# A change to a kernel

A Trainium2 kernel in raw Bass for eight cores. Each change is traced through the code before it is run; then its result is given, and at the end why.

## The inputs

From the reference program:

~~~python
kernel_name = 'mk_seq_preln_d1_jaxref_1024_f5beac'
def setup_inputs(seed: int = 0):
    np.random.seed(seed)
    _w = jnp.asarray
    def _L0_attn_setup():
        import jax, jax.numpy as jnp
        import numpy as np
        HEADS = 16
        key = jax.random.key(seed)
        k0, k1, k2, k3 = jax.random.split(key, 4)
        B, S, E, D = (4, 2048, 1024, 64)
        return {'x': jax.random.normal(k0, (B, S, E), dtype=jnp.float32), 'Wq': jax.random.normal(k1, (E, D), dtype=jnp.float32) * E ** (-0.5), 'Wk': jax.random.normal(k2, (E, D), dtype=jnp.float32) * E ** (-0.5), 'Wv': jax.random.normal(k3, (E, D), dtype=jnp.float32) * E ** (-0.5)}
    _L0_attn_in = _L0_attn_setup()
    def _L0_ffn_setup():
        import jax, jax.numpy as jnp
        import numpy as np
        DIM = 1024
        def _reference_tuple_inner(x, W_r, W_k, W_v, mu_r, mu_k):
            B, T, C = x.shape
            x_prev = jnp.concatenate([jnp.zeros((B, 1, C), x.dtype), x[:, :-1, :]], axis=1)
            xr = mu_r * x + (1.0 - mu_r) * x_prev
            xk = mu_k * x + (1.0 - mu_k) * x_prev
            r = jax.nn.sigmoid(jnp.einsum('btc,dc->btd', xr, W_r))
            k = jnp.einsum('btc,dc->btd', xk, W_k)
            k_act = jnp.square(jax.nn.relu(k))
            out = r * jnp.einsum('btc,dc->btd', k_act, W_v)
            new_state = x[:, -1, :]
            return (out, new_state)
        key = jax.random.key(seed)
        ks = jax.random.split(key, 6)
        B, T, C = (8, 2048, DIM)
        x = jax.random.normal(ks[0], (B, T, C), dtype=jnp.float32)
        s = 1.0 / np.sqrt(C)
        W_r = jax.random.uniform(ks[1], (C, C), jnp.float32, -s, s)
        W_k = jax.random.uniform(ks[2], (C, C), jnp.float32, -s, s)
        W_v = jax.random.uniform(ks[3], (C, C), jnp.float32, -s, s)
        mu_r = jax.random.uniform(ks[4], (C,), jnp.float32)
        mu_k = jax.random.uniform(ks[5], (C,), jnp.float32)
        return {'x': x, 'W_r': W_r, 'W_k': W_k, 'W_v': W_v, 'mu_r': mu_r, 'mu_k': mu_k}
    _L0_ffn_in = _L0_ffn_setup()
    _d = {
        "L0_attn_x": _L0_attn_in["x"],
        "L0_attn_Wq": _L0_attn_in["Wq"],
        "L0_attn_Wk": _L0_attn_in["Wk"],
        "L0_attn_Wv": _L0_attn_in["Wv"],
        "L0_ffn_W_r": _L0_ffn_in["W_r"],
        "L0_ffn_W_k": _L0_ffn_in["W_k"],
        "L0_ffn_W_v": _L0_ffn_in["W_v"],
        "L0_ffn_mu_r": _L0_ffn_in["mu_r"],
        "L0_ffn_mu_k": _L0_ffn_in["mu_k"],
    }
    _x0 = _d["L0_attn_x"]
    _d["L0_attn_x"] = jax.random.normal(jax.random.fold_in(jax.random.key(seed), 1), (4, 4096, 1024), dtype=_x0.dtype)
    del _x0
    return _d
~~~

## The kernel

This version passes the check below. Parts that the changes do not touch are left out, as marked.

~~~python
import numpy as np
from contextlib import ExitStack
import concourse.bass as bass
import concourse.mybir as mybir
from concourse.bass_utils import run_bass_kernel_spmd
F32 = mybir.dt.float32
BF16 = mybir.dt.bfloat16
AF = mybir.ActivationFunctionType
ALU = mybir.AluOpType
AX = mybir.AxisListType
S = 4096
C = 1024
D = 64
CT = 8
KT = 32
TT = 32
TOWN = 16
EPS = 1e-5
RC = 1.0 / C
NPT = 16
NA = 8
NF2 = 20
NB = 64
FBLK = [1, 2, 3, 0]
LN2SEQ = [3] + list(range(4, 16)) + [0, 1, 2]
LN2OUT = [3, 4, 5, 6, 7, 0, 1, 2] + list(range(8, 16))
_PROGRAM_CACHE = {}
def unit_order():
# ... lines 29 to 55 left out
def build_program():
    nc = bass.Bass("TRN2", target_bir_lowering=False)
    x_in = nc.dram_tensor("x_in", [S, C], F32, kind="ExternalInput").ap()
    wqk_in = nc.dram_tensor("wqk_in", [128, 8 * 128], F32, kind="ExternalInput").ap()
    wv_in = nc.dram_tensor("wv_in", [128, 8 * D], F32, kind="ExternalInput").ap()
    wr_in = nc.dram_tensor("wr_in", [128, 8 * C], F32, kind="ExternalInput").ap()
    wk_in = nc.dram_tensor("wk_in", [128, 8 * C], F32, kind="ExternalInput").ap()
    wv2_in = nc.dram_tensor("wv2_in", [128, 8 * C], F32, kind="ExternalInput").ap()
    mu_in = nc.dram_tensor("mu_in", [128, 16], F32, kind="ExternalInput").ap()
    xh_in = nc.dram_tensor("xh_in", [128, 8], F32, kind="ExternalInput").ap()
    hmask_in = nc.dram_tensor("hmask_in", [128, 1], F32, kind="ExternalInput").ap()
    idsw_in = nc.dram_tensor("idsw_in", [128, 256], F32, kind="ExternalInput").ap()
    y_out = nc.dram_tensor("y_out", [2048, C], F32, kind="ExternalOutput").ap()
    groups = unit_order()
    units = [u for g in groups for u in g]
    NU = len(units)
# ... lines 72 to 107 left out
    with ctx:
        idsw = e(nc.sbuf_tensor("idsw", [128, 256], BF16))
        mu = e(nc.sbuf_tensor("mu", [128, 16], F32))
        hmask = e(nc.sbuf_tensor("hmask", [128, 1], F32))
        xh = e(nc.sbuf_tensor("xh", [128, 8], F32))
        onesf = e(nc.sbuf_tensor("onesf", [128, 128], F32))
        mhalf = e(nc.sbuf_tensor("mhalf", [128, 2], F32))
        dumb = e(nc.sbuf_tensor("dumb", [128, 4], F32))
        bnst = e(nc.sbuf_tensor("bnst", [128, 4, 12], F32))
        ag = e(nc.sbuf_tensor("ag", [128, TT, 2], F32))
        nmean = e(nc.sbuf_tensor("nmean", [128, TT], F32))
        vpe = e(nc.sbuf_tensor("vpe", [128, TT], F32))
        rstd = e(nc.sbuf_tensor("rstd", [128, TT], F32))
        so = e(nc.sbuf_tensor("so", [128, TOWN], F32))
        sp = e(nc.sbuf_tensor("sp", [128, TOWN], F32))
        nmean2 = e(nc.sbuf_tensor("nmean2", [128, TOWN], F32))
        vpe2 = e(nc.sbuf_tensor("vpe2", [128, TOWN], F32))
        rstd2 = e(nc.sbuf_tensor("rstd2", [128, TOWN], F32))
        nmr2 = e(nc.sbuf_tensor("nmr2", [128, TOWN], F32))
        negm = e(nc.sbuf_tensor("negm", [128, KT], F32))
        ellp = e(nc.sbuf_tensor("ellp", [128, KT * 8], F32))
        ell = e(nc.sbuf_tensor("ell", [128, KT], F32))
        rell = e(nc.sbuf_tensor("rell", [128, KT], F32))
        hx = e(nc.sbuf_tensor("hx", [128, 16], F32))
        hs = e(nc.sbuf_tensor("hs", [128, 8], F32))
        hz = e(nc.sbuf_tensor("hz", [128, 8], F32))
        junkL = e(nc.sbuf_tensor("junkL", [128, 3, 1024 + KT], BF16))
        vs = e(nc.sbuf_tensor("vs", [128, KT * D], BF16))
        def opens(cms):
            return [cm.__enter__() for cm in cms]
        def closes(cms):
            for cm in reversed(cms):
                cm.__exit__(None, None, None)
        wqk_cm = [nc.sbuf_tensor("wqk", [128, 8, 128], BF16),
                  nc.sbuf_tensor("wv", [128, 8, D], BF16)]
        wqk, wv = opens(wqk_cm)
        closes(wqk_cm)
        xf_cm = [nc.sbuf_tensor("xf", [128, TOWN, D], F32)]
        xf, = [e(cm) for cm in xf_cm]
        p0_cm = [nc.sbuf_tensor("P0", [128, 16, 2048], BF16)]
        P0, = opens(p0_cm)
        closes(p0_cm)
        x1_cm = [nc.sbuf_tensor("x1", [128, TOWN, C], F32)]
        x1, = [e(cm) for cm in x1_cm]
        r1a_cm = [nc.sbuf_tensor("xst", [128, 8, C], F32),
                  nc.sbuf_tensor("zst", [128, 8, C], BF16),
                  nc.sbuf_tensor("zT", [128, 2, 8, 1024], BF16)]
        xst, zst, zT = opens(r1a_cm)
        closes(r1a_cm)
        r1b_cm = [nc.sbuf_tensor("wr", [128, 8, C], BF16),
                  nc.sbuf_tensor("wk", [128, 8, C], BF16),
                  nc.sbuf_tensor("wv2", [128, 8, C], BF16),
                  nc.sbuf_tensor("z1T", [128, 8, 1040], BF16)]
        wr, wk, wv2, z1T = [e(cm) for cm in r1b_cm]
        fold_cm = [nc.sbuf_tensor("fold", [128, 896], F32)]
        fold, = opens(fold_cm)
        closes(fold_cm)
        r1c_cm = [nc.sbuf_tensor("xr", [128, 8, 512], BF16),
                  nc.sbuf_tensor("z1", [128, 2, C], BF16),
                  nc.sbuf_tensor("z1k", [128, C], BF16),
                  nc.sbuf_tensor("fill1", [128, 448], F32)]
        xr, z1, z1k, _f1 = [e(cm) for cm in r1c_cm]
        r2a_cm = [nc.sbuf_tensor("qk1", [128, S], BF16),
                  nc.sbuf_tensor("qk2", [128, S], BF16),
                  nc.sbuf_tensor("Prot", [128, 4, 2048], BF16),
                  nc.sbuf_tensor("junk", [128, 3, 1024], BF16),
                  nc.sbuf_tensor("vT", [128, 2, 512], BF16),
                  nc.sbuf_tensor("v_sb", [128, 4, 2, 4, D], BF16)]
        qk1, qk2, Prot, junk, vT, v_sb = opens(r2a_cm)
        closes(r2a_cm)
        r2b_cm = [nc.sbuf_tensor("dxk", [128, 2, 8, 512], BF16),
                  nc.sbuf_tensor("rr", [128, 4, C], BF16),
                  nc.sbuf_tensor("ka", [128, 8, 512], BF16),
                  nc.sbuf_tensor("tmp", [128, C], F32),
                  nc.sbuf_tensor("out_tok", [128, TOWN, D], F32),
                  nc.sbuf_tensor("rl", [128, 2, 1024], BF16)]
# ... lines 184 to 186 left out
        F = [e(nc.psum_tensor(f"F{i}", [128, 1024], F32)) for i in range(2)]
        tx_cm = [nc.psum_tensor(f"tx{i}", [128, 8, 128], BF16) for i in range(2)]
        tx = opens(tx_cm)
        closes(tx_cm)
        F.append(e(nc.psum_tensor("F2", [128, 1024], F32)))
        tb_cm = [nc.psum_tensor(f"tb{i}", [128, 8, 128], BF16) for i in range(2)]
        tb = opens(tb_cm)
        closes(tb_cm)
        tf_cm = [nc.psum_tensor(f"tf{i}", [128, 512], F32) for i in range(2)]
        tf = opens(tf_cm)
        closes(tf_cm)
        acc = e(nc.psum_tensor("acc", [128, TOWN, D], F32))
        sem = lambda name: e(nc.semaphore(name))
        D_ID = sem("D_ID")
        D_WQK = sem("D_WQK")
        D_WV = sem("D_WV")
        D_C = sem("D_C")
        D_X = [sem(f"D_X{s}") for s in range(8)]
        D_ZT = [sem(f"D_ZT{s}") for s in range(8)]
        D_R = [sem(f"D_R{t}") for t in range(TOWN)]
        D_WR = sem("D_WR")
        D_WK = sem("D_WK")
        D_WV2 = sem("D_WV2")
        D_T2 = [sem(f"D_T2{i}") for i in range(2)]
        D_Y = sem("D_Y")
        V_C = sem("V_C")
        V_ST = sem("V_ST")
        G_ST = sem("G_ST")
        G_Z = sem("G_Z")
        P_T = sem("P_T")
        A_T = sem("A_T")
        V_T = sem("V_T")
        P_QK = sem("P_QK")
        V_QK = sem("V_QK")
        P_SW = sem("P_SW")
        V_SW = sem("V_SW")
        P_V = sem("P_V")
        V_V = sem("V_V")
        P_VT = sem("P_VT")
        V_VT = sem("V_VT")
        P_MX = sem("P_MX")
        V_MX = sem("V_MX")
        P_S = sem("P_S")
        A_EXP = sem("A_EXP")
        V_VS = sem("V_VS")
        P_O = sem("P_O")
        A_TOK = sem("A_TOK")
        G_XF = sem("G_XF")
# ... lines 235 to 238 left out
        V_NM = sem("V_NM")
        A_SD = sem("A_SD")
# ... lines 241 to 245 left out
        V_D = sem("V_D")
        V_XR = sem("V_XR")
        V_XK = sem("V_XK")
        P_R = sem("P_R")
        A_SIG = sem("A_SIG")
        P_K = sem("P_K")
        A_RL = sem("A_RL")
        A_KA = sem("A_KA")
        P_F = sem("P_F")
        V_TMP = sem("V_TMP")
        V_Y = sem("V_Y")
        P_H = sem("P_H")
        V_H = sem("V_H")
        G_H = sem("G_H")
        block = e(nc.Block())
        def own_p(kt):
            return P0[:, kt, :] if kt < 16 else Prot[:, kt % 4, :]
        zt_n = lambda i: 16 * ((i - NPT) // 8 + 1)
        def vkt(kt):
            return v_sb[:, kt // 8, (kt // 4) % 2, kt % 4, :]
        c_blk = lambda q: 16 + 512 * (FBLK[q] % 2)
        xr_n = lambda q, j: 8 + j if q == 0 else 2 * q + 10 + j // 2
        xk_n = lambda q: 8 + q
        LN2GRP = [(3, 8), (8, 16), (0, 3)]
        ln2_grp = lambda t_: 0 if 3 <= t_ < 8 else 1 if t_ >= 8 else 2
        x1_n = lambda q, j: 2 + 4 * q + j
        NP2 = 3
        GX1 = {1: 1, 3: 2, 4: 3}
        vx1_n = lambda s: s + 1 - sum(p < s for p in GX1)
        t2_n = lambda s: 16 * ((s - NP2) // 2 + 1)
        @block.sync
        def _(sy):
            def load_x(i):
                if i >= 8:
                    sy.wait_ge(G_Z, i - 7)
                sy.dma_start(out=xst[:, i % 8, :],
                             in_=x_in[i * 128:(i + 1) * 128, :]).then_inc(D_X[i % 8], 16)
            def turn_z(i):
                sc = i // 8
                sy.wait_ge(G_Z, i + 1)
                if i % 8 == 0:
                    sy.wait_ge(P_QK, 2 * (sc - 2) + 2)
                    sy.wait_ge(P_V, 2 * (sc - 2) + 2)
                sy.dma_start_transpose(
                    out=zT[:, sc % 2, :, (i % 8) * 128:(i % 8 + 1) * 128],
                    in_=zst[:, i % 8, :]).then_inc(D_ZT[i % 8], 16)
            for i in range(24):
                load_x(i)
# ... lines 294 to 299 left out
            for i in range(26, TT):
                load_x(i)
            sy.dma_start(out=mu[:, :], in_=mu_in).then_inc(D_C, 16)
            sy.dma_start(out=hmask[:, :], in_=hmask_in).then_inc(D_C, 16)
            sy.dma_start(out=xh[:, :], in_=xh_in).then_inc(D_C, 16)
            for i in range(24, TT):
                turn_z(i)
            for t_ in range(TOWN):
                sy.wait_ge(P_O, out_pos[t_] + 1)
                sy.dma_start(out=x1[:, t_, :],
                             in_=x_in[t_ * 128:(t_ + 1) * 128, :]).then_inc(D_R[t_], 16)
            for s in range(NP2, 5):
                c0 = 16 + 128 * (LN2SEQ[s] % 8)
                sy.wait_ge(A_Z1, s + 1)
                sy.dma_start_transpose(out=z1T[:, :, c0:c0 + 128],
                                       in_=z1[:, s % 2, :]).then_inc(D_T2[s % 2], 16)
            for q in range(4):
                if q < 3:
                    for j in range(4):
# ... lines 319 to 321 left out
                        if s < 16:
                            sy.wait_ge(A_Z1, s + 1)
                        else:
                            sy.wait_ge(D_T2[s % 2], t2_n(s - 2))
                        if q >= 1:
                            sy.wait_ge(V_XK, xk_n(q - 1))
                        sy.dma_start_transpose(
                            out=z1T[:, :, c0:c0 + 128],
                            in_=z1[:, s % 2, :] if s < 16 else z1k[:, :]
                            ).then_inc(D_T2[s % 2], 16)
                for j in range(4):
                    t_ = 4 * FBLK[q] + j
                    for h in range(2 if 4 * q + j == 15 else 1):
                        cs = slice(512 * h, 512 * h + 512) if 4 * q + j == 15 else slice(0, C)
                        sy.wait_ge(V_Y, 4 * q + j + 1 + h)
                        sy.dma_start(out=y_out[t_ * 128:(t_ + 1) * 128, cs],
                                     in_=x1[:, t_, cs]).then_inc(D_Y, 16)
            sy.wait_ge(D_Y, 16 * (TOWN + 1))
        @block.gpsimd
        def _(g):
# ... lines 342 to 345 left out
            g.wait_ge(V_C, 2)
            def scale(a, w, n):
                g.wait_ge(V_ST, 3 * (a + w))
                g.tensor_scalar(nmean[:, a:a + w], ag[:, a:a + w, 0], -1.0, None,
                                ALU.mult).then_inc(G_ST, 1)
                g.tensor_scalar(vpe[:, a:a + w], ag[:, a:a + w, 1], EPS, None,
                                ALU.add).then_inc(G_ST, 1)
                g.wait_ge(G_ST, 3 * n + 2)
                g.tensor_tensor(rstd[:, a:a + w], vpe[:, a:a + w],
                                bass.AP(mhalf, 0, [[2, 128], [0, w]]),
                                ALU.pow).then_inc(G_ST, 1)
                g.wait_ge(G_ST, 3 * n + 3)
            def apply(i):
                if NPT <= i - 8:
                    g.wait_ge(D_ZT[i % 8], zt_n(i - 8))
                elif i >= 8:
                    g.wait_ge(P_T, i - 7)
                g.tensor_scalar(zst[:, i % 8, :], xst[:, i % 8, :],
                                nmean[:, i:i + 1], rstd[:, i:i + 1],
                                ALU.add, ALU.mult).then_inc(G_Z, 1)
            for h in range(TT // 2):
                scale(2 * h, 2, h)
                apply(2 * h)
                apply(2 * h + 1)
                if h == 1:
                    g.dma_start(out=wv[:, :, :].rearrange("p a b -> p (a b)"),
                                in_=wv_in).then_inc(D_WV, 16)
            g.wait_ge(G_Z, TT)
            for i in range(TT - 8, TT):
                g.wait_ge(D_ZT[i % 8], zt_n(i))
            g.dma_start(out=wr[:, :, :].rearrange("p a b -> p (a b)"),
                        in_=wr_in).then_inc(D_WR, 16)
            for t_ in range(TOWN):
                g.wait_ge(D_R[t_], 16)
# ... lines 380 to 418 left out
        def _(v):
            v.memset(mhalf[:, :], -0.5).then_inc(V_C, 1)
            v.memset(onesf[:, :], 1.0).then_inc(V_C, 1)
            v.memset(dumb[:, :], 0.0).then_inc(V_C, 1)
            def stats_a(i):
                v.wait_ge(D_X[i % 8], 16 * (i // 8 + 1))
                v.bn_stats(bnst[:, i % 4, 0:6], xst[:, i % 8, 0:512]).then_inc(V_ST, 1)
            def stats_b(i):
                v.bn_stats(bnst[:, i % 4, 6:12], xst[:, i % 8, 512:1024]).then_inc(V_ST, 1)
                v.wait_ge(V_ST, 3 * i + 2)
                v.bn_aggr(ag[:, i, :], bnst[:, i % 4, :]).then_inc(V_ST, 1)
            def stats(i):
                stats_a(i)
                stats_b(i)
            def t_evac(i):
                v.wait_ge(P_T, i + 1)
                v.tensor_copy(zT[:, i // 8, :, (i % 8) * 128:(i % 8 + 1) * 128],
                              tx[i % 2][:, :, :]).then_inc(V_T, 1)
            def qk_evac(n):
                v.wait_ge(P_QK, n + 1)
                v.tensor_copy(qk1[:, n * 512:(n + 1) * 512], tf[0][:, :]).then_inc(V_QK, 1)
            def sw_evac(n):
                v.wait_ge(P_SW, n + 1)
                v.tensor_copy(qk2[:, n * 512:(n + 1) * 512], tf[1][:, :]).then_inc(V_SW, 1)
            def v_evac(sc):
                v.wait_ge(P_V, 2 * sc + 2)
                v.tensor_copy(vT[:, sc % 2, :], tf[1][:, :]).then_inc(V_V, 1)
            def vt_evac(sc):
                v.wait_ge(P_VT, sc + 1)
                v.tensor_copy(v_sb[:, sc, :, :, :],
                              tb[1][:, 0:4, :].rearrange("p m (h d) -> p h m d", d=D)
                              ).then_inc(V_VT, 1)
            def mx(n):
                v.wait_ge(P_MX, n + 1)
                v.reduce_max(negm[:, 4 * n:4 * n + 4],
                             tf[0][:, :].rearrange("p (a b) -> p a b", b=128),
                             axis=AX.X, negate=True).then_inc(V_MX, 1)
            for i in range(9):
                stats(i)
            qk_evac(0)
            stats_a(9)
            sw_evac(0)
            stats_b(9)
            mx(0)
            stats(10)
            stats(11)
            stats(12)
            t_evac(8)
            stats(13)
            qk_evac(1)
            t_evac(9)
            t_evac(10)
            sw_evac(1)
            mx(1)
            t_evac(11)
            stats(14)
            v_evac(0)
            stats(15)
            qk_evac(2)
            stats_a(16)
            vt_evac(0)
            mx(2)
            sw_evac(2)
            stats_b(16)
            t_evac(12)
            stats_a(17)
            t_evac(13)
            stats_b(17)
            t_evac(14)
            t_evac(15)
            stats(18)
            qk_evac(3)
            stats_a(19)
            sw_evac(3)
            mx(3)
            stats_b(19)
            stats(20)
            stats(21)
            v_evac(1)
            stats(22)
            vt_evac(1)
            stats(23)
            stats(24)
            stats(25)
            qk_evac(4)
            sw_evac(4)
            mx(4)
            qk_evac(5)
            stats_a(26)
            sw_evac(5)
            mx(5)
            stats_b(26)
            stats(27)
            v_evac(2)
            stats(28)
            vt_evac(2)
# ... lines 515 to 525 left out
            for kt in range(KT):
# ... lines 527 to 532 left out
                v.tensor_scalar(vs[:, kt * D:(kt + 1) * D], vkt(kt),
                                rell[:, kt:kt + 1], None, ALU.mult).then_inc(V_VS, 1)
            def ln2_x1(s):
                t_ = LN2SEQ[s]
                v.wait_ge(D_R[t_], 16)
                v.wait_ge(G_XF, 4 * t_ + 4)
                v.tensor_tensor(
                    x1[:, t_, :], x1[:, t_, :],
                    bass.AP(out_tok, t_ * D, [[TOWN * D, 128], [0, 16], [1, D]]),
                    ALU.add).then_inc(V_X1, 1)
            def ln2_stats(i):
# ... lines 544 to 551 left out
                v.scalar_tensor_tensor(w, xf[:, a:b, :], 0.125, o,
                                       ALU.mult, ALU.add).then_inc(V_ST2, 1)
                v.wait_ge(V_ST2, n + 1)
                v.scalar_tensor_tensor(od, bass.AP(so, a, [[TOWN, 128], [1, b - a], [0, D]]),
                                       -1.0 / D, o, ALU.mult, ALU.add).then_inc(V_ST2, 1)
                v.wait_ge(V_ST2, n + 3)
                v.tensor_tensor(w, w, od, ALU.mult).then_inc(V_ST2, 1)
                v.wait_ge(V_ST2, n + 4)
                v.reduce_sum(sp[:, a:b], w, axis=AX.X).then_inc(V_ST2, 1)
                v.wait_ge(V_ST2, n + 5)
                v.scalar_tensor_tensor(vpe2[:, a:b], sp[:, a:b], 1.0 / D, vpe[:, a:b],
                                       ALU.mult, ALU.add).then_inc(V_ST2, 1)
                v.scalar_tensor_tensor(nmean2[:, a:b], so[:, a:b], -1.0 / D, ag[:, a:b, 0],
                                       ALU.mult, ALU.subtract).then_inc(V_ST2, 1)
            def ln2_shift(i):
                a, b = LN2GRP[i]
                if i == 0:
                    v.wait_ge(A_SD, 1)
                    v.reciprocal(rstd2[:, a:b], vpe2[:, a:b]).then_inc(R_ST2, 1)
                v.wait_ge(V_ST2, 7 * i + 7)
                v.wait_ge(R_ST2, i + 1)
                v.tensor_tensor(nmr2[:, a:b], nmean2[:, a:b], rstd2[:, a:b],
                                ALU.mult).then_inc(V_NM, 1)
            def mix_d(c0, w, o, q, n_d):
                v.tensor_tensor(dxk[:, q % 2, :, o:o + w], z1T[:, :, c0:c0 + w],
                                z1T[:, :, c0 - 1:c0 + w - 1], ALU.subtract).then_inc(V_D, 1)
                v.wait_ge(V_D, n_d)
            def mix_r(c0, w, o, q):
                for ct in range(CT):
                    ins = v.scalar_tensor_tensor(
                        xr[:, ct, o:o + w], dxk[:, q % 2, ct, o:o + w], mu[:, ct:ct + 1],
                        z1T[:, ct, c0 - 1:c0 + w - 1], ALU.mult, ALU.add)
                    if ct == CT - 1 or q == 0 and o == 0:
                        ins.then_inc(V_XR, 1)
            def mix_k(q):
                c0 = c_blk(q)
                v.wait_ge(V_XR, xr_n(q, 3))
                for ct in range(CT):
                    ins = v.scalar_tensor_tensor(
                        dxk[:, q % 2, ct, :], dxk[:, q % 2, ct, :], mu[:, 8 + ct:9 + ct],
                        z1T[:, ct, c0 - 1:c0 + 511], ALU.mult, ALU.add)
                    if ct == CT - 1 or q == 0:
                        ins.then_inc(V_XK, 1)
            v.wait_ge(A_TOK, 1)
            v.wait_ge(G_XF, 4 * 8)
# ... lines 597 to 620 left out
            for q in range(4):
                mix_k(q)
                if q == 1:
# ... lines 624 to 629 left out
                    v.tensor_scalar(hs[:, 5:7], hs[:, 0:2], RC, None,
                                    ALU.mult).then_inc(V_H, 1)
                    v.wait_ge(V_H, 5)
                    v.tensor_tensor(hs[:, 2:3], hs[:, 5:6], hs[:, 5:6],
                                    ALU.mult).then_inc(V_H, 1)
                    v.wait_ge(V_H, 6)
                    v.scalar_tensor_tensor(hs[:, 3:4], hs[:, 6:7], EPS, hs[:, 2:3],
                                           ALU.add, ALU.subtract).then_inc(V_H, 1)
                if q == 0:
# ... lines 639 to 642 left out
                    v.tensor_tensor(hx[:, 8:16], hx[:, 0:8], hx[:, 0:8],
                                    ALU.mult).then_inc(V_H, 1)
                    v.wait_ge(A_TOK, 3)
                    v.wait_ge(G_XF, 4 * TOWN)
# ... lines 647 to 657 left out
                if q == 2:
# ... lines 659 to 661 left out
                    v.tensor_scalar(hz[:, :], hx[:, 0:8], hs[:, 5:6], hs[:, 4:5],
                                    ALU.subtract, ALU.mult).then_inc(V_H, 1)
                    v.wait_ge(V_H, 8)
                    v.tensor_scalar(z1T[:, :, 15], hz[:, :], hmask[:, 0:1], None,
                                    ALU.mult).then_inc(V_H, 1)
                    v.wait_ge(V_H, 9)
                if q < 3:
# ... lines 669 to 679 left out
                for j in range(4):
# ... lines 681 to 685 left out
                    if 4 * q + j < 15:
                        v.tensor_tensor(tmp[:, :], F[(8 + j) % 3][:, :], rr[:, j, :],
                                        ALU.mult).then_inc(V_TMP, 1)
                        v.wait_ge(V_TMP, 4 * q + j + 1)
                        v.tensor_tensor(x1[:, t_, :], x1[:, t_, :], tmp[:, :],
                                        ALU.add).then_inc(V_Y, 1)
                    else:
                        for h in range(2):
                            cs = slice(512 * h, 512 * h + 512)
                            v.wait_ge(P_F, 16 + h)
                            v.tensor_tensor(tmp[:, cs], F[(8 + j) % 3][:, cs], rr[:, j, cs],
                                            ALU.mult).then_inc(V_TMP, 1)
                            v.wait_ge(V_TMP, 16 + h)
                            v.tensor_tensor(x1[:, t_, cs], x1[:, t_, cs], tmp[:, cs],
                                            ALU.add).then_inc(V_Y, 1)
        @block.tensor
        def _(t):
            ident = idsw[:, 0:128]
            swap = idsw[:, 128:256]
            def T(i):
                t.wait_ge(G_Z, i + 1)
                if i - 2 >= NA:
                    t.wait_ge(V_T, i - 1 - NA)
                elif i >= 2:
                    t.wait_ge(A_T, i - 1)
                for ct in range(CT):
                    ins = t.transpose(tx[i % 2][:, ct, :],
                                      zst[:, i % 8, ct * 128:(ct + 1) * 128], ident)
                ins.then_inc(P_T, 1)
            def QK(n):
                if n == 0:
                    t.wait_ge(D_WQK, 16)
                if n < 2:
                    t.wait_ge(A_T, 4 * n + 4)
                elif n < 4:
                    t.wait_ge(V_T, 4 * n + 4 - NA)
                else:
                    for i in range(4 * n, 4 * n + 4):
                        t.wait_ge(D_ZT[i % 8], zt_n(i))
                if n >= 1:
                    t.wait_ge(V_MX, n)
                for ct in range(CT):
                    ins = t.matmul(tf[0][:, :], wqk[:, ct, :],
                                   zT[:, (n // 2) % 2, ct, (n % 2) * 512:(n % 2 + 1) * 512],
                                   start=(ct == 0), stop=(ct == CT - 1),
                                   skip_group_check=True)
                ins.then_inc(P_QK, 1)
            def SW(n):
                t.wait_ge(V_QK, n + 1)
                if n % 2:
                    t.wait_ge(V_SW, n)
                elif n:
                    t.wait_ge(V_VT, n // 2)
                t.matmul(tf[1][:, :], swap, qk1[:, n * 512:(n + 1) * 512],
                         start=True, stop=True, skip_group_check=True).then_inc(P_SW, 1)
            def MX(n):
                h = slice(64, 128) if n else slice(0, 64)
                kk, qq = (qk1, qk2) if n else (qk2, qk1)
                t.wait_ge(V_QK, n + 1)
                if n == 0:
                    t.wait_ge(V_SW, 1)
                for a in range(4):
                    kt = 4 * n + a
                    ins = t.matmul(tf[0][:, a * 128:(a + 1) * 128],
                                   kk[h, kt * 128:(kt + 1) * 128], qq[h, 0:512:4],
                                   start=True, stop=True, skip_group_check=True,
                                   tile_position=(64 if n else 0, 0))
                ins.then_inc(P_MX, 1)
            def VP(sc):
                if sc == 0:
                    t.wait_ge(D_WV, 16)
                t.wait_ge(V_SW, 2 * sc + 2)
                for ct in range(CT):
                    for h in range(2):
                        ins = t.matmul(tf[1][64 * h:64 * h + 64, :], wv[:, ct, :],
                                       zT[:, sc % 2, ct, h * 512:(h + 1) * 512],
                                       start=(ct == 0), stop=(ct == CT - 1),
                                       skip_group_check=True, tile_position=(0, 64 * h))
                        if ct == CT - 1:
                            ins.then_inc(P_V, 1)
            def VT(sc):
                t.wait_ge(V_V, sc + 1)
                for m in range(4):
                    ins = t.transpose(tb[1][:, m, :],
                                      vT[:, sc % 2, m * 128:(m + 1) * 128], ident)
                ins.then_inc(P_VT, 1)
            def fill(u_):
                kt, i0, w = units[u_]
                if u_ in g_first:
                    t.wait_ge(V_SW, g_first[u_] + 1)
                if u_ == NF2:
                    t.wait_ge(V_T, NPT - NA)
                if f_prev[u_] >= 0:
                    t.wait_ge(A_EXP, f_prev[u_] + 1)
                f = F[f_of[u_]]
                t.matmul(f[:, 0:512], qk2[0:64, kt * 128:(kt + 1) * 128],
                         qk1[0:64, i0:i0 + 512], start=True, stop=True,
                         skip_group_check=True, tile_position=(0, 0)).then_inc(P_S, 1)
                if w == 1024:
                    t.matmul(f[:, 512:1024], qk1[64:128, kt * 128:(kt + 1) * 128],
                             qk2[64:128, i0 + 512:i0 + 1024], start=True, stop=True,
                             skip_group_check=True, tile_position=(64, 0)).then_inc(P_S, 1)
            def out_mm(kt):
                t.wait_ge(V_VS, 3 * kt + 3)
                for i, t_ in enumerate(LN2OUT):
                    ins = t.matmul(acc[:, t_, :], own_p(kt)[:, t_ * 128:(t_ + 1) * 128],
                                   vs[:, kt * D:(kt + 1) * D],
                                   start=(kt == out_seq[0] and i % 8 == 0), stop=(kt == KT - 1),
                                   skip_group_check=True)
                    if i == 15 or kt == KT - 1 and i == 7:
                        ins.then_inc(P_O, 1)
            begun = 0
            def scores(n):
                nonlocal begun
                for _ in range(n):
                    fill(begun)
                    begun += 1
            t.wait_ge(D_ID, 16)
            T(0)
            T(1)
            T(2)
            T(3)
            QK(0)
            T(4)
            T(5)
            SW(0)
            T(6)
            MX(0)
            scores(1)
            T(7)
            scores(2)
            QK(1)
            scores(1)
            T(8)
            T(9)
            T(10)
            SW(1)
            MX(1)
            T(11)
            scores(1)
            VP(0)
            QK(2)
            scores(1)
            VT(0)
            scores(1)
            MX(2)
            SW(2)
            scores(2)
            T(12)
            scores(1)
            T(13)
            scores(1)
            T(14)
            scores(1)
            T(15)
            scores(2)
            QK(3)
            scores(2)
            SW(3)
            MX(3)
            scores(2)
            VP(1)
            scores(3)
            VT(1)
            scores(8)
            QK(4)
            scores(3)
            SW(4)
            MX(4)
            scores(6)
            QK(5)
            scores(3)
            SW(5)
            MX(5)
            scores(1)
            VP(2)
            scores(3)
            VT(2)
            scores(7)
            QK(6)
            scores(3)
            SW(6)
            MX(6)
            scores(3)
            QK(7)
            scores(3)
            SW(7)
            MX(7)
            scores(1)
            VP(3)
            scores(2)
            VT(3)
            assert begun == NB
            t.wait_ge(V_MX, 8)
            t.wait_ge(V_VT, 4)
            for u_ in range(NB, NU):
                fill(u_)
                if u_ in out_after:
                    out_mm(out_after[u_])
            for kt in out_seq[len(out_after):]:
                out_mm(kt)
            t.wait_ge(A_EXP, NU)
            for kt in range(KT):
                for h in range(2):
# ... lines 890 to 895 left out
                    if kt == KT - 1:
                        ins.then_inc(P_H, 1)
            def T2(s, n, to):
                t.wait_ge(A_Z1, n)
                for ct in range(CT):
                    src = (z1k[:, ct * 128:(ct + 1) * 128] if s == 0
                           else z1[:, s % 2, ct * 128:(ct + 1) * 128])
                    ins = t.transpose(to[:, ct, :], src, ident)
                ins.then_inc(P_T2, 1)
            def R(q, j):
                if q == 0 and j == 0:
# ... lines 907 to 915 left out
                for ct in range(CT):
                    if q == 0 and j == 0:
                        t.wait_ge(V_XR, ct + 1)
                    for hh in range(2):
                        ins = t.matmul(f[:, hh * 512:(hh + 1) * 512],
# ... lines 921 to 923 left out
                                       skip_group_check=True)
                ins.then_inc(P_R, 1)
            def K(q, k_):
                if q == 0 and k_ == 0:
                    t.wait_ge(D_WK, 16)
                else:
                    t.wait_ge(V_XK, xk_n(q) if q else 8)
                if k_ < 3:
                    t.wait_ge(A_SIG, 4 * q + k_ + 1)
                else:
                    t.wait_ge(A_RL, 4 * q + 1)
                for dd in range(2):
                    dt = 2 * k_ + dd
                    for ct in range(CT):
                        if q == 0 and k_ == 0 and dd == 0:
                            t.wait_ge(V_XK, ct + 1)
                        ins = t.matmul(F[k_ % 3][:, dd * 512:(dd + 1) * 512],
# ... lines 941 to 943 left out
                                       skip_group_check=True)
                ins.then_inc(P_K, 1)
            def V(q, j):
                if j == 0:
# ... lines 948 to 958 left out
                for i in range(16):
# ... lines 960 to 965 left out
                    if i == 15 or last and i == 7:
                        ins.then_inc(P_F, 1)
            T2(1, 1, tx[1])
            T2(0, 2, tx[0])
# ... lines 970 to 992 left out
        def _(sc):
            sc.wait_ge(V_C, 3)
            sc.activation(dumb[:, 1:2], dumb[:, 0:1], AF.Exp)
            def t_evac(i):
                sc.wait_ge(P_T, i + 1)
                sc.activation(zT[:, i // 8, :, (i % 8) * 128:(i % 8 + 1) * 128],
                              tx[i % 2][:, :, :], AF.Copy).then_inc(A_T, 1)
            def exps(u_):
                kt, i0, w = units[u_]
                if u_ in g_first:
                    sc.wait_ge(V_MX, g_first[u_] + 1)
                if i0 == 0 and kt >= 20:
                    sc.wait_ge(P_O, out_pos[kt - 4] + 1)
                if i0 < 2048:
                    dst = own_p(kt)[:, i0:i0 + w]
                elif i0 == 2048:
                    dst = junk[:, u_ % 3, :]
                else:
                    dst = junkL[:, u_ % 3, 31 - kt:31 - kt + 1024]
                sc.wait_ge(P_S, ps_after[u_])
                sc.activation(dst, F[f_of[u_]][:, 0:w], AF.Exp, bias=negm[:, kt:kt + 1],
                              accum_out=ellp[:, ell_col[u_]:ell_col[u_] + 1]
                              ).then_inc(A_EXP, 1)
            for i in range(NA):
                t_evac(i)
            for u_ in range(NU):
                exps(u_)
            sc.activation(dumb[:, 2:3], dumb[:, 0:1], AF.Sqrt)
            sc.wait_ge(P_O, KT)
            sc.activation(out_tok[:, 3:8, :], acc[:, 3:8, :], AF.Copy).then_inc(A_TOK, 1)
            sc.activation(out_tok[:, 0:3, :], acc[:, 0:3, :], AF.Copy).then_inc(A_TOK, 1)
            sc.wait_ge(P_O, KT + 1)
            sc.activation(out_tok[:, 8:16, :], acc[:, 8:16, :], AF.Copy).then_inc(A_TOK, 1)
            def ln2_apply(s):
                t_ = LN2SEQ[s]
                if s in GX1:
                    sc.wait_ge(G_X1, GX1[s])
                else:
                    sc.wait_ge(V_X1, vx1_n(s))
                sc.wait_ge(V_NM, ln2_grp(t_) + 1)
# ... lines 1033 to 1038 left out
                sc.activation(z1k[:, :] if s == 0 else z1[:, s % 2, :], x1[:, t_, :],
                              AF.Identity,
                              bias=nmr2[:, t_:t_ + 1],
                              scale=rstd2[:, t_:t_ + 1]).then_inc(A_Z1, 1)
            def sig(q, j):
                sc.wait_ge(P_R, 4 * q + j + 1)
                if q >= 1:
                    sc.wait_ge(V_TMP, 4 * (q - 1) + j + 1)
                f = F[j % 3] if j < 3 else F[1]
                sc.activation(rr[:, j, :], f[:, :], AF.Sigmoid).then_inc(A_SIG, 1)
            def relu_sq(q, k_):
                sc.wait_ge(P_K, 4 * q + k_ + 1)
                sc.activation(rl[:, k_ % 2, :], F[k_ % 3][:, :], AF.Relu).then_inc(A_RL, 1)
                if q >= 1 and k_ == 0:
                    sc.wait_ge(P_F, 4 * q)
                sc.wait_ge(A_RL, 4 * q + k_ + 1)
                sc.activation(ka[:, 2 * k_:2 * k_ + 2, :].rearrange("p a b -> p (a b)"),
                              rl[:, k_ % 2, :], AF.Square).then_inc(A_KA, 1)
# ... lines 1057 to 1100 left out
    def rows(w):
        n = w.shape[1]
        return np.ascontiguousarray(w.reshape(8, 128, n).transpose(1, 0, 2).reshape(128, 8 * n))
# ... lines 1104 to 1135 left out
~~~

## The check

Each version is built for the chip and then run in the instruction-level simulator with its race detector on. The run must end, and the outputs must be finite and agree with the reference within bounds. A version can fail by a data race, a semaphore race, a deadlock, NaN or inf, wrong values, a read of memory that it has not written, or a refusal by the build. The simulator fills memory that was never written with NaN and refuses most reads of bytes that still belong to an earlier tile. The race detector takes semaphore waits and drains, with what follows from them, as order. Queue order serves between TensorE's matmuls and transposes, except in the row-tile case below; on another engine it does not order a compute instruction's write after an earlier compute instruction's read, whatever the distance. It also counts as data races, when nothing orders them, two engines on one PSUM bank and 32-partition quadrant, reads included; two matmuls from different row tiles of one tiling mode into one bank and quadrant; and two Pool instructions in which different Q7 cores both read or both write the same 16 partitions, the cores being counted from each operand's start partition. A wait on an engine's compute instruction covers its earlier compute instructions. Most reads of SBUF or PSUM bytes last written under another tensor's name are refused, padding included.

## Change 1, to the kernel above

~~~diff
--- before.py
+++ after.py
@@ -19,6 +19,7 @@
 RC = 1.0 / C
 NPT = 16
 NA = 8
+AZT = [5, 11, 15]
 NF2 = 20
 NB = 64
 FBLK = [1, 2, 3, 0]
@@ -118,6 +119,7 @@
         nmean = e(nc.sbuf_tensor("nmean", [128, TT], F32))
         vpe = e(nc.sbuf_tensor("vpe", [128, TT], F32))
         rstd = e(nc.sbuf_tensor("rstd", [128, TT], F32))
+        nmr1 = e(nc.sbuf_tensor("nmr1", [128, TT], F32))
         so = e(nc.sbuf_tensor("so", [128, TOWN], F32))
         sp = e(nc.sbuf_tensor("sp", [128, TOWN], F32))
         nmean2 = e(nc.sbuf_tensor("nmean2", [128, TOWN], F32))
@@ -213,6 +215,8 @@
         V_ST = sem("V_ST")
         G_ST = sem("G_ST")
         G_Z = sem("G_Z")
+        G_NM = sem("G_NM")
+        A_Z = sem("A_Z")
         P_T = sem("P_T")
         A_T = sem("A_T")
         V_T = sem("V_T")
@@ -258,6 +262,10 @@
         V_H = sem("V_H")
         G_H = sem("G_H")
         block = e(nc.Block())
+        def z_done(i):
+            if i in AZT:
+                return A_Z, AZT.index(i) + 1
+            return G_Z, i + 1 - sum(a < i for a in AZT)
         def own_p(kt):
             return P0[:, kt, :] if kt < 16 else Prot[:, kt % 4, :]
         zt_n = lambda i: 16 * ((i - NPT) // 8 + 1)
@@ -277,12 +285,12 @@
         def _(sy):
             def load_x(i):
                 if i >= 8:
-                    sy.wait_ge(G_Z, i - 7)
+                    sy.wait_ge(*z_done(i - 8))
                 sy.dma_start(out=xst[:, i % 8, :],
                              in_=x_in[i * 128:(i + 1) * 128, :]).then_inc(D_X[i % 8], 16)
             def turn_z(i):
                 sc = i // 8
-                sy.wait_ge(G_Z, i + 1)
+                sy.wait_ge(*z_done(i))
                 if i % 8 == 0:
                     sy.wait_ge(P_QK, 2 * (sc - 2) + 2)
                     sy.wait_ge(P_V, 2 * (sc - 2) + 2)
@@ -365,12 +373,17 @@
                                 ALU.add, ALU.mult).then_inc(G_Z, 1)
             for h in range(TT // 2):
                 scale(2 * h, 2, h)
+                if 2 * h + 1 in AZT:
+                    i = 2 * h + 1
+                    g.tensor_tensor(nmr1[:, i:i + 1], nmean[:, i:i + 1], rstd[:, i:i + 1],
+                                    ALU.mult).then_inc(G_NM, 1)
                 apply(2 * h)
-                apply(2 * h + 1)
+                if 2 * h + 1 not in AZT:
+                    apply(2 * h + 1)
                 if h == 1:
                     g.dma_start(out=wv[:, :, :].rearrange("p a b -> p (a b)"),
                                 in_=wv_in).then_inc(D_WV, 16)
-            g.wait_ge(G_Z, TT)
+            g.wait_ge(*z_done(TT - 1))
             for i in range(TT - 8, TT):
                 g.wait_ge(D_ZT[i % 8], zt_n(i))
             g.dma_start(out=wr[:, :, :].rearrange("p a b -> p (a b)"),
@@ -462,41 +475,40 @@
             mx(0)
             stats(10)
             stats(11)
-            stats(12)
+            qk_evac(1)
             t_evac(8)
-            stats(13)
-            qk_evac(1)
+            sw_evac(1)
+            mx(1)
             t_evac(9)
             t_evac(10)
-            sw_evac(1)
-            mx(1)
             t_evac(11)
-            stats(14)
+            stats(12)
+            stats(13)
+            qk_evac(2)
+            stats_a(14)
+            sw_evac(2)
+            mx(2)
+            stats_b(14)
+            stats(15)
             v_evac(0)
-            stats(15)
-            qk_evac(2)
-            stats_a(16)
+            t_evac(12)
+            t_evac(13)
             vt_evac(0)
-            mx(2)
-            sw_evac(2)
-            stats_b(16)
-            t_evac(12)
-            stats_a(17)
-            t_evac(13)
-            stats_b(17)
+            stats(16)
             t_evac(14)
             t_evac(15)
-            stats(18)
+            stats(17)
             qk_evac(3)
-            stats_a(19)
+            stats_a(18)
             sw_evac(3)
             mx(3)
-            stats_b(19)
+            stats_b(18)
+            stats(19)
             stats(20)
+            v_evac(1)
             stats(21)
-            v_evac(1)
+            vt_evac(1)
             stats(22)
-            vt_evac(1)
             stats(23)
             stats(24)
             stats(25)
@@ -703,7 +715,7 @@
             ident = idsw[:, 0:128]
             swap = idsw[:, 128:256]
             def T(i):
-                t.wait_ge(G_Z, i + 1)
+                t.wait_ge(*z_done(i))
                 if i - 2 >= NA:
                     t.wait_ge(V_T, i - 1 - NA)
                 elif i >= 2:
@@ -712,7 +724,7 @@
                     ins = t.transpose(tx[i % 2][:, ct, :],
                                       zst[:, i % 8, ct * 128:(ct + 1) * 128], ident)
                 ins.then_inc(P_T, 1)
-            def QK(n):
+            def QK(n, a=0, b=CT):
                 if n == 0:
                     t.wait_ge(D_WQK, 16)
                 if n < 2:
@@ -724,12 +736,13 @@
                         t.wait_ge(D_ZT[i % 8], zt_n(i))
                 if n >= 1:
                     t.wait_ge(V_MX, n)
-                for ct in range(CT):
+                for ct in range(a, b):
                     ins = t.matmul(tf[0][:, :], wqk[:, ct, :],
                                    zT[:, (n // 2) % 2, ct, (n % 2) * 512:(n % 2 + 1) * 512],
                                    start=(ct == 0), stop=(ct == CT - 1),
                                    skip_group_check=True)
-                ins.then_inc(P_QK, 1)
+                if b == CT:
+                    ins.then_inc(P_QK, 1)
             def SW(n):
                 t.wait_ge(V_QK, n + 1)
                 if n % 2:
@@ -751,11 +764,11 @@
                                    start=True, stop=True, skip_group_check=True,
                                    tile_position=(64 if n else 0, 0))
                 ins.then_inc(P_MX, 1)
-            def VP(sc):
+            def VP(sc, a=0, b=CT):
                 if sc == 0:
                     t.wait_ge(D_WV, 16)
                 t.wait_ge(V_SW, 2 * sc + 2)
-                for ct in range(CT):
+                for ct in range(a, b):
                     for h in range(2):
                         ins = t.matmul(tf[1][64 * h:64 * h + 64, :], wv[:, ct, :],
                                        zT[:, sc % 2, ct, h * 512:(h + 1) * 512],
@@ -801,6 +814,14 @@
                     fill(begun)
                     begun += 1
             t.wait_ge(D_ID, 16)
+            def QK2(n):
+                QK(n, 0, 4)
+                scores(1)
+                QK(n, 4, CT)
+            def VP2(sc):
+                VP(sc, 0, 4)
+                scores(1)
+                VP(sc, 4, CT)
             T(0)
             T(1)
             T(2)
@@ -813,67 +834,67 @@
             MX(0)
             scores(1)
             T(7)
-            scores(2)
-            QK(1)
+            scores(1)
+            QK2(1)
             scores(1)
             T(8)
             T(9)
-            T(10)
             SW(1)
             MX(1)
+            T(10)
+            scores(2)
             T(11)
             scores(1)
-            VP(0)
-            QK(2)
+            QK2(2)
+            scores(2)
+            SW(2)
+            MX(2)
             scores(1)
-            VT(0)
-            scores(1)
-            MX(2)
-            SW(2)
+            VP2(0)
             scores(2)
             T(12)
             scores(1)
             T(13)
-            scores(1)
+            VT(0)
+            scores(2)
             T(14)
             scores(1)
             T(15)
-            scores(2)
-            QK(3)
-            scores(2)
+            QK2(3)
+            scores(1)
             SW(3)
             MX(3)
             scores(2)
-            VP(1)
+            VP2(1)
             scores(3)
             VT(1)
-            scores(8)
-            QK(4)
-            scores(3)
+            scores(5)
+            QK2(4)
+            scores(2)
             SW(4)
             MX(4)
             scores(6)
-            QK(5)
-            scores(3)
+            QK2(5)
+            scores(2)
             SW(5)
             MX(5)
             scores(1)
-            VP(2)
-            scores(3)
+            VP2(2)
+            scores(2)
             VT(2)
-            scores(7)
-            QK(6)
-            scores(3)
+            scores(6)
+            QK2(6)
+            scores(2)
             SW(6)
             MX(6)
-            scores(3)
-            QK(7)
-            scores(3)
+            scores(2)
+            QK2(7)
+            scores(2)
             SW(7)
             MX(7)
             scores(1)
-            VP(3)
-            scores(2)
+            VP2(3)
+            scores(1)
             VT(3)
             assert begun == NB
             t.wait_ge(V_MX, 8)
@@ -1013,9 +1034,24 @@
                 sc.activation(dst, F[f_of[u_]][:, 0:w], AF.Exp, bias=negm[:, kt:kt + 1],
                               accum_out=ellp[:, ell_col[u_]:ell_col[u_] + 1]
                               ).then_inc(A_EXP, 1)
-            for i in range(NA):
+            def apply(i):
+                sc.wait_ge(G_NM, AZT.index(i) + 1)
+                if i >= 8:
+                    sc.wait_ge(P_T, i - 7)
+                sc.activation(zst[:, i % 8, :], xst[:, i % 8, :], AF.Identity,
+                              bias=nmr1[:, i:i + 1], scale=rstd[:, i:i + 1]).then_inc(A_Z, 1)
+            for i in range(4):
                 t_evac(i)
-            for u_ in range(NU):
+            apply(5)
+            for i in range(4, NA):
+                t_evac(i)
+            for u_ in range(4):
+                exps(u_)
+            apply(11)
+            for u_ in range(4, 17):
+                exps(u_)
+            apply(15)
+            for u_ in range(17, NU):
                 exps(u_)
             sc.activation(dumb[:, 2:3], dumb[:, 0:1], AF.Sqrt)
             sc.wait_ge(P_O, KT)
~~~

### Trace

1. The hunks in order.
 - Constants: `AZT = [5, 11, 15]`.
 - SBUF: `nmr1` [128, 32] F32, 128 bytes per partition.
 - Semaphores: `G_NM`, `A_Z`.
 - `z_done(i)` gives (`A_Z`, index+1) for AZT tiles, else (`G_Z`, i+1 minus the AZT tiles below i).
 - SP: `load_x` and `turn_z` wait on `z_done`.
 - Pool: writes `nmr1` for tiles 5, 11 and 15, skips `apply` of those, and ends on `z_done(31)`.
 - DVE: stats and evacuations reordered.
 - PE: `T` waits on `z_done`; `QK` and `VP` take a range of `ct`; `QK2` and `VP2` put one fill between halves; the order of `T`, `SW`, `MX`, `VP`, `VT` and `scores` changes.
 - ACT: its own `apply` for 5, 11, 15, placed among `t_evac` and `exps`.

2. Counts of `z_done`. Tile 0 gives `G_Z` 1, tile 4 gives 5, tile 5 gives `A_Z` 1, tile 6 gives `G_Z` 6, tile 10 gives 10, tile 12 gives 11, tile 16 gives 14, tile 31 gives 29. Pool applies 32 − 3 = 29 tiles, in index order, so the last count is reached and each value names its own tile. The printed `G_Z` waits were all replaced.

3. ACT's `apply` operands. `zst = Identity(rstd*x + nmr1)` with `nmr1 = nmean*rstd` and `nmean = -mean` equals the old `(x + nmean)*rstd`. The Trainium skill gives ACTIVATE as `func(scale*in + bias)` with [128,1] pointer operands, so both pointers are legal. Who writes `nmr1` and `rstd`? Pool writes `rstd`, waits `G_ST` at `3*n + 3`, then writes `nmr1` with `G_NM`. ACT waits `G_NM` 1, 2 or 3. That wait covers Pool's earlier `rstd` and, through `V_ST` at `3*(a+w)`, the load into `xst`.

4. Slot reuse. Could `zst` slot 5 be rewritten too early? Pool's `apply(13)` waits `P_T` 6, which is T(5), and T(5) waited on `A_Z` 1. ACT's `apply(11)` writes slot 3 after `P_T` 4, and `apply(15)` writes slot 7 after `P_T` 8. Pool's `apply(19)` and `apply(23)` wait `P_T` 12 and 16, whose transposes waited `A_Z` 2 and 3. For `xst`, `load_x(13)`, `load_x(19)` and `load_x(23)` wait `A_Z` 1, 2 and 3. These close on the waits quoted.

5. ACT's early queue. `apply(5)` needs `G_NM` 1, hence `V_ST` 18, from stats 0 to 5, which lead the DVE queue. QK(0) needs only `A_T` 4, issued before `apply(5)`. `apply(11)` follows exps 0 to 3. PE issues fill 0 after MX(0), fill 1 after T(7), fill 2 inside QK2(1), fill 3 after it, all before T(8). `G_NM` 2 needs `V_ST` 36, stats through 11, placed after `mx(0)` on DVE. The only ACT-produced values QK(1) takes are `A_T` 8, issued before the exps. No cycle in this part, apart from the units' own waits, whose table is left out.

6. Fill totals. Through QK2(1) and the next fill: 4; before T(11): 6; after: 7; QK2(2): 8; then 10 before SW(2); 11 before VP2(0), which makes 12; 14 before T(12), 15 after; 17 before T(14), 18 after; QK2(3): 19; 20 before SW(3); 22, then VP2(1): 23; 26; 31; QK2(4): 32; 34; 40; QK2(5): 41; 43; 44; VP2(2): 45; 47; 53; QK2(6): 54; 56; 58; QK2(7): 59; 61; 62; VP2(3): 63; 64. The assertion `begun == NB` holds. Fill 20, the first that may use F2 over `tx`, comes after T(15) and waits `V_T` 8.
 `unit_order` is left out, so whether a fill moved ahead of SW(2) or SW(3) belongs to a group that waits for that SW cannot be settled here.

7. Splitting of QK and VP. In QK2(1) the first half writes `tf[0]` with `start` at ct 0, then a fill writes F0 or F1, then the second half continues. `F` tensors occupy other banks than `tf`, so the fill's `start=True` clears nothing of the open group. `P_QK` is incremented once, under `if b == CT`. `VP` increments `P_V` only at `ct == CT - 1`, twice per `sc` as before. Repeating the waits in the second half is harmless. This closes.

8. PE against DVE at block 1. PE: T(8), T(9), SW(1), MX(1), T(10), two fills, T(11). DVE: `qk_evac(1)`, `t_evac(8)`, `sw_evac(1)`, `mx(1)`, `t_evac(9)`, `t_evac(10)`, `t_evac(11)`. SW(1) needs `V_QK` 2 and, being odd, `V_SW` 1; both are earlier on DVE. T(10) needs `V_T` 1, from `t_evac(8)`, before `sw_evac(1)`. T(11) needs `V_T` 2, from `t_evac(9)`. QK2(2) needs `V_T` 4 and `V_MX` 2. All are reachable.

9. PE against DVE at block 2. The new PE order is QK2(2), `scores(2)`, `SW(2)`, `MX(2)`, `scores(1)`, `VP2(0)`, `scores(2)`, T(12), a fill, T(13), `VT(0)`. Is every wait of `SW(2)` fed from before it? The unchanged body reads:
 `t.wait_ge(V_QK, n + 1)`
 `if n % 2: t.wait_ge(V_SW, n)`
 `elif n: t.wait_ge(V_VT, n // 2)`
 With n = 2 it needs `V_QK` 3, which `qk_evac(2)` gives, and `V_VT` 1.
 `V_VT` is incremented only in `vt_evac`, the first time in `vt_evac(0)`, after `v.wait_ge(P_VT, sc + 1)`, that is `P_VT` 1. `P_VT` is incremented only at the end of `VT(sc)`, first by `VT(0)`. `VT(0)` now stands behind `SW(2)` on the same PE queue, with `VP2(0)` between them. The old order had VP(0), QK(2), `VT(0)`, MX(2), SW(2), so the wait was met there.

10. Can anything get past that wait? PE cannot reach `VT(0)` while SW(2)'s wait stands; the Trainium skill's reordering on PE pulls weight loads ahead only, and matmuls keep program order. DVE independently stops at `sw_evac(2)` on `P_SW` 3, ahead of `v_evac(0)` and `vt_evac(0)`. So PE waits for `V_VT` 1, which needs a later PE instruction. The cycle is present on every schedule.

11. Later even blocks. SW(4) needs `V_VT` 2 and VT(1) comes before it; SW(6) needs `V_VT` 3 and VT(2) comes before it. Only n = 2 was moved ahead of its VT. The wait also used to protect `tf[1]`, which shares a bank with `tb[1]`. With VP(0) moved after SW(2), `t.wait_ge(V_SW, 2 * sc + 2)` asks only for `V_SW` 2, which would not cover `sw_evac(2)`'s read of `tf[1]` before VP2(0) rewrites it. That would be a second fault, but PE never gets there.

12. Weighing. The ACT applies, the `z_done` counts, the slot reuse and the split groups hold in the printed lines. The certain fault is the wait for `V_VT` 1 in `SW(2)`, met before the possible overwrite in `VP2(0)`. The forecast is a stall at `SW(2)` with DVE held in `sw_evac(2)`, and every other engine eventually blocked behind them.

Verdict before the run: it deadlocks (chance of passing: 2 in 100).

### Result

The version deadlocked.

~~~text
DeadlockException: Deadlock detected!
simulate(): machine quiescent with 5 timeline(s) still parked — deadlock:
  Core 0: PE waits for DVE, DVE waits for PE.
  Core 0: PE is stuck at I-1565 (EventSemaphore, just before kernel.py:752): V_VT (Sem158) is 0 and must be >= 1. DVE I-677 (TensorCopy, kernel.py:461) would add 1, but comes 19 instructions after I-658, where DVE is stuck; 3 more instructions would add to it.
  Core 0: DVE is stuck at I-658 (EventSemaphore, just before kernel.py:455): P_SW (Sem153) is 2 and must be >= 3. PE I-1566 (Matmult, kernel.py:752) would add 1, but comes 1 instruction after I-1565, where PE is stuck; 5 more instructions would add to it.
  Core 0: ACT is stuck at I-3761 (EventSemaphore, just before kernel.py:1034): P_S (Sem161) is 12 and must be >= 14. PE I-1573 (Matmult, kernel.py:794) would add 1, but comes 8 instructions after I-1565, where PE is stuck; 243 more instructions would add to it.
  Core 0: PL is stuck at I-312 (EventSemaphore, just before kernel.py:357): V_ST (Sem143) is 43 and must be >= 48. DVE I-662 (BNStats, kernel.py:440) would add 1, but comes 4 instructions after I-658, where DVE is stuck; 52 more instructions would add to it.
  Core 0: SP is stuck at I-82 (EventSemaphore, just before kernel.py:289): G_Z (Sem145) is 12 and must be >= 13. PL I-320 (TensorScalarPtr, kernel.py:371) would add 1, but comes 8 instructions after I-312, where PL is stuck; 16 more instructions would add to it.
~~~

## Trying a fix

Step 9 found it: the message's `V_VT` 0 against 1 is SW(2)'s wait, and `P_SW` 2 against 3 is DVE in `sw_evac(2)`. SW(2) must await `V_SW` 2, VP(0) `V_SW` 3 (step 11's hazard), and SW(3) takes over `V_VT` 1, keeping the new order.

~~~diff
--- before.py
+++ after.py
@@ -746,7 +746,7 @@
             def SW(n):
                 t.wait_ge(V_QK, n + 1)
-                if n % 2:
+                if n == 2 or n % 2:
                     t.wait_ge(V_SW, n)
-                elif n:
+                if n == 3 or n > 2 and n % 2 == 0:
                     t.wait_ge(V_VT, n // 2)
                 t.matmul(tf[1][:, :], swap, qk1[:, n * 512:(n + 1) * 512],
@@ -768,5 +768,5 @@
                 if sc == 0:
                     t.wait_ge(D_WV, 16)
-                t.wait_ge(V_SW, 2 * sc + 2)
+                t.wait_ge(V_SW, max(3, 2 * sc + 2))
                 for ct in range(a, b):
                     for h in range(2):
~~~

Users of the `tf[1]` bank now run SW(1), SW(2), VP(0), VT(0), SW(3), each after the evacuation before it, and each awaited count comes from an earlier PE instruction. The open risk is the left-out unit table: twenty fills precede SW(3) against sixteen before, and `apply(15)` stands behind seventeen exps. Should one of those units need group 3, a second deadlock would show. No space or count total changes. Chance of passing: 66 in 100.

The patched version passed the check.

The pass confirms that the patch cures the cycle; nothing of the change is given up. The open risk, over left-out units, did not come true. `VP(0)`'s higher wait was not tested alone, so the race it guards against rests on the code. SW(3)'s waits for `V_SW` 3 and `V_VT` 1 add no order: its `V_QK` 4 already covers `vt_evac(0)` and `sw_evac(2)` on DVE. Nor did SW(2) have to await `V_SW` 2: its `V_QK` 3 comes from `qk_evac(2)`, which follows `sw_evac(1)` on DVE. The patched version was not run on a chip.

## Why change 1 failed

A wait can be met only if its producer does not itself depend on a later instruction of the waiting queue. `SW`'s `V_VT` wait had been right while `VT(0)` stood ahead of `SW(2)`. That rule comes from the code's waits and the deadlock report.

A chip would hang too: the Trainium skill on hangs lists an unsatisfiable set of semaphore waits as a cause.

The trace in hindsight. The forecast was right, and by the true cause: steps 9 and 10 decided it, and the message shows both parks.

The fill totals of step 6 agree with the printed `P_S` 12 if the ten fills before SW(2) include two of width 1024; the table of widths is left out. Its doubt, over the left-out `unit_order`, is settled in effect: the patched version passed with the same fill order.

Step 11's second fault, `VP2(0)` overwriting `tf[1]`, was not run; the patched version closes it with `V_SW` 3.

To carry over. When instructions on one queue are reordered, recompute for each moved one every wait value that was derived from the old order, and check both that its producer does not now depend on an instruction behind it and that the buffer's newest reader is still covered by a wait.
